# Linear cross-attention plus an SVD-factored feed-forward block over 32 batches

A Trainium2 kernel in raw Bass, and a series of changes to it. Each change is traced through the code, then its result is given.

The kernel takes the 32 batches as 16 pairs, and each pair passes through a software pipeline of steps with eight slots each. Steps -1 to 2 and 13 to 15 are written out, and a `Fori` loop covers steps 3 to 12. SP issues the loads and stores, PE does the matmuls and transposes into eight named PSUM banks, ACT does exponentials and copies, DVE does maxima, sums and splits, and the pool does subtractions, powers and products. In the first steps the `prep` runs and `w_eff` also build the weight matrices in banks that the pipeline uses later, counted by `prep_mm` (PE has filled a bank) and `prep_sb` (DVE has read it). All order between engines comes from counting semaphores, waited for in the pipeline at values computed from the pair and the slot, and in the setup at fixed values.

## The inputs

The reference program's inputs, by name, type and shape:

~~~text
x: float32 [32, 64, 512]
ctx_4096: float32 [32, 64, 512]
L0_xattn_Wq: float32 [512, 64]
L0_xattn_Wk: float32 [512, 64]
L0_xattn_Wv: float32 [512, 64]
L0_xattn_Wo: float32 [64, 512]
L0_xattn_bo: float32 [64]
L0_xattn_g: float32 [1, 64, 1]
L0_ffn_U_top: float32 [512, 64]
L0_ffn_S_top: float32 [64]
L0_ffn_Vh_top: float32 [64, 512]
L0_ffn_U_tail: float32 [512, 448]
L0_ffn_S_tail: float32 [448]
L0_ffn_Vh_tail: float32 [448, 512]
L0_ffn_U_tail_r: float32 [512, 4]
L0_ffn_S_tail_r: float32 [4]
L0_ffn_Vh_tail_r: float32 [4, 512]
L0_ffn_alpha: float32 [64]
L0_ffn_beta: float32 [64]
L0_ffn_D: float32 [4]
L0_ffn_R: float32 [4, 4]
L0_ffn_bias: float32 [512]
~~~

## The kernel

This version passes the check below.

~~~python
from contextlib import ExitStack
import concourse.bass as bass
from concourse import mybir
ALU = mybir.AluOpType
ACT = mybir.ActivationFunctionType
AX = mybir.AxisListType
F32 = mybir.dt.float32
F32R = mybir.dt.float32r
P = 128
BATCH, C, N = 32, 64, 512
HEADS, DH = 8, 64
HID = HEADS * DH
PAIRS = BATCH // 2
TILES = HID // P
CHUNKS = N // P
U = 2 * TILES
R_TOP, R_INT = 64, 4
R_TAIL = N - R_TOP
SCALE = float(DH) ** -0.5
LN_EPS = 1e-5
NORM_EPS = 1e-12
BANK = 512
N_PREP = 15
def xattn_ffn(nc, x, ctx, Wq, Wk, Wv, Wo, bo, g, U_top, S_top, Vh_top, U_tail, S_tail, Vh_tail,
              U_tail_r, S_tail_r, Vh_tail_r, alpha, beta, D, R, bias, out):
    es = ExitStack()
    with es:
        def sb(name, shape, dt=F32):
            return es.enter_context(nc.sbuf_tensor(name, shape, dt))
        def sem(name):
            return es.enter_context(nc.semaphore(name))
        def bank(name):
            return es.enter_context(nc.psum_tensor(name, [P, BANK], F32))
        ps_kl = bank("ps_kl")
        ps_ql = bank("ps_ql")
        ps_kt = bank("ps_kt")
        ps_qt = bank("ps_qt")
        ps_m = bank("ps_m")
        ps_o = bank("ps_o")
        ps_x0 = bank("ps_x0")
        ps_x1 = bank("ps_x1")
        prep_banks = 2 * [ps_o, ps_ql, ps_qt, ps_x0] + [ps_o, ps_ql, ps_qt] + [ps_o, ps_x0, ps_o, ps_o]
        ident = sb("ident", [P, P])
        ident_r = sb("ident_r", [P, P], F32R)
        batch_of = sb("batch_of", [P, 2])
        minus_half = sb("minus_half", [P, 2 * CHUNKS])
        U_sb = sb("U_sb", [P, 4, N])
        Ur_sb = sb("Ur_sb", [P, 4, R_INT])
        UT_hi = sb("UT_hi", [P, 4, N], F32R)
        UT_lo = sb("UT_lo", [P, 4, N], F32R)
        Vh_sb = sb("Vh_sb", [P, 4, N])
        Vh_hi = sb("Vh_hi", [P, 4, N], F32R)
        Vh_lo = sb("Vh_lo", [P, 4, N], F32R)
        Vhr_sb = sb("Vhr_sb", [R_INT, N])
        R_sb = sb("R_sb", [R_INT, R_INT])
        s_col = sb("s_col", [P, 4])
        head_col = sb("head_col", [R_TOP, 4])
        tail_col = sb("tail_col", [R_INT, 3])
        BmT = sb("BmT", [R_INT, N])
        RBmT = sb("RBmT", [R_INT, N])
        Wff_hi = sb("Wff_hi", [P, 4, N], F32R)
        Wff_lo = sb("Wff_lo", [P, 4, N], F32R)
        Wq_dup = sb("Wq_dup", [P, TILES, 2 * C])
        Wk_dup = sb("Wk_dup", [P, TILES, 2 * C])
        WqT_hi = sb("WqT_hi", [P, HID], F32R)
        WqT_lo = sb("WqT_lo", [P, HID], F32R)
        WkT_hi = sb("WkT_hi", [P, HID], F32R)
        WkT_lo = sb("WkT_lo", [P, HID], F32R)
        Wv_sb = sb("Wv_sb", [P, TILES, C])
        Wo_sb = sb("Wo_sb", [C, HID])
        WoT = sb("WoT", [P, TILES, C])
        VO = sb("VO", [P, HEADS, 2, C])
        g_col = sb("g_col", [P, 1])
        g8 = sb("g8", [P, 1])
        bo_col = sb("bo_col", [P, 1])
        bias_bc = sb("bias_bc", [P, N])
        xin = sb("xin", [P, N])
        cin = sb("cin", [P, N])
        xres = sb("xres", [P, N])
        xhat = sb("xhat", [P, N])
        x_hi = sb("x_hi", [P, N], F32R)
        x_lo = sb("x_lo", [P, N], F32R)
        c_hi = sb("c_hi", [P, N], F32R)
        c_lo = sb("c_lo", [P, N], F32R)
        xs = [sb(f"xs{i}", [P, 2, N], F32R) for i in range(2)]
        cs = [sb(f"cs{i}", [P, 2, N], F32R) for i in range(2)]
        ctxT = [sb(f"ctxT{i}", [P, CHUNKS, P]) for i in range(2)]
        st1 = sb("st1", [P, 6])
        mv1 = sb("mv1", [P, 2])
        var1 = sb("var1", [P, 1])
        rstd1 = sb("rstd1", [P, 1])
        nm_k = sb("nm_k", [P, U])
        sum_k = [sb(f"sum_k{i}", [P, TILES, 2]) for i in range(2)]
        rk = sb("rk", [P, TILES, 2])
        ek = [sb(f"ek{i}", [P, N]) for i in range(2)]
        ekT = [sb(f"ekT{i}", [P, CHUNKS, P]) for i in range(4)]
        nm_q = [sb(f"nm_q{i}", [P, HEADS], F32R) for i in range(2)]
        eq = [sb(f"eq{i}", [P, HEADS, DH]) for i in range(4)]
        sum_q = [sb(f"sum_q{i}", [P, HEADS]) for i in range(4)]
        rq = [sb(f"rq{i}", [P, HEADS]) for i in range(4)]
        qn = [sb(f"qn{i}", [P, HEADS, DH]) for i in range(4)]
        qT = [sb(f"qT{i}", [P, TILES, P]) for i in range(8)]
        M_sb = sb("M_sb", [P, HID])
        G_sb = [sb(f"G_sb{i}", [P, TILES, 2, C]) for i in range(2)]
        o_sb = sb("o_sb", [P, N])
        o_sq = sb("o_sq", [P, N])
        ssq_c = sb("ssq_c", [P, CHUNKS, 2])
        rnorm = sb("rnorm", [P, CHUNKS, 2])
        on_sb = sb("on_sb", [P, N])
        x1 = sb("x1", [P, N])
        x1b = sb("x1b", [P, N])
        st2 = sb("st2", [P, 6])
        mv2 = sb("mv2", [P, 2])
        var2 = sb("var2", [P, 1])
        rstd2 = sb("rstd2", [P, 1])
        x1hat = sb("x1hat", [P, N])
        zT_hi = sb("zT_hi", [P, 4, P], F32R)
        zT_lo = sb("zT_lo", [P, 4, P], F32R)
        y = sb("y", [P, N])
        wk_in = sem("wk_in")
        wq_in = sem("wq_in")
        wo_in = sem("wo_in")
        u_in = sem("u_in")
        v_in = sem("v_in")
        b_in = sem("b_in")
        vh_hi, vh_lo = sem("vh_hi"), sem("vh_lo")
        const_a = sem("const_a")
        prep_col = sem("prep_col")
        prep_mm = sem("prep_mm")
        prep_sb = sem("prep_sb")
        prep_hi = sem("prep_hi")
        xin_in, cin_in, xres_in = sem("xin_in"), sem("cin_in"), sem("xres_in")
        x_mv, x_var, x_rs, x_hat = sem("x_mv"), sem("x_var"), sem("x_rs"), sem("x_hat")
        x_hi_ok, x_lo_ok, c_hi_ok, c_lo_ok = sem("x_hi_ok"), sem("x_lo_ok"), sem("c_hi_ok"), sem("c_lo_ok")
        xs_in, cs_in = sem("xs_in"), sem("cs_in")
        k_logits, k_max, k_exp = sem("k_logits"), sem("k_max"), sem("k_exp")
        k_tr, k_trsb = sem("k_tr"), sem("k_trsb")
        ctx_tr, ctx_trsb = sem("ctx_tr"), sem("ctx_trsb")
        m_done, m_sb, rk_ok = sem("m_done"), sem("m_sb"), sem("rk_ok")
        g_done, g_sb = sem("g_done"), sem("g_sb")
        q_logits, q_max, q_shift, q_exp = sem("q_logits"), sem("q_max"), sem("q_shift"), sem("q_exp")
        q_sum, q_rec, q_norm, q_tr, q_trsb = sem("q_sum"), sem("q_rec"), sem("q_norm"), sem("q_tr"), sem("q_trsb")
        o_done, o_ok, sq_ok, ssq_done = sem("o_done"), sem("o_ok"), sem("sq_ok"), sem("ssq_done")
        ssq_ok, rn_ok, rn_bc = sem("ssq_ok"), sem("rn_ok"), sem("rn_bc")
        on_ok, x1_ok, x1b_ok = sem("on_ok"), sem("x1_ok"), sem("x1b_ok")
        z_mv, z_var, z_rs, z_ok = sem("z_mv"), sem("z_var"), sem("z_rs"), sem("z_ok")
        z_tr, z_hi, z_lo = sem("z_tr"), sem("z_hi"), sem("z_lo")
        ffn_done, y_ok, y_out = sem("ffn_done"), sem("y_ok"), sem("y_out")
        x_d = x.rearrange("(q b) c n -> q (b c) n", b=2)
        ctx_d = ctx.rearrange("(q b) c n -> q (b c) n", b=2)
        out_d = out.rearrange("(q b) c n -> q (b c) n", b=2)
        def wait(eng, s, value):
            if isinstance(value, int) and value <= 0:
                return
            eng.wait_ge(s, value)
        def upto(count, last=PAIRS):
            return min(count, last) if isinstance(count, int) else count
        def on(q):
            return not isinstance(q, int) or 0 <= q < PAIRS
        def steps(eng, step):
            for p in range(-1, 3):
                step(p, p % 2)
            with eng.Fori(1, PAIRS // 2 - 2) as i:
                step(2 * i + 1, 1)
                step(2 * i + 2, 0)
            for p in range(PAIRS - 3, PAIRS):
                step(p, p % 2)
        Y, Z, L = PAIRS - 3, PAIRS - 2, PAIRS - 1
        first_runs = {(-1, 0): (1, 2), (-1, 1): (3, 4), (-1, 2): (5, 6), (-1, 3): (7, 8), (-1, 4): (9, 10)}
        w_eff_runs = {(-1, 5): (0, 0), (-1, 6): (0, 1), (-1, 7): (1, 0), (0, 0): (1, 1),
                      (0, 1): (2, 0), (0, 2): (2, 1), (0, 4): (3, 0), (0, 5): (3, 1)}
        block = es.enter_context(nc.Block())
        U_LOADS, V_LOADS, B_LOADS = 13, 4, 5
        @block.sync
        def _(sp):
            def load(dst, src, s):
                sp.dma_start(dst, src).then_inc(s, 16)
            def col(v):
                return v.rearrange("(n a) -> n a", a=1)
            def load_cin(q):
                wait(sp, c_lo_ok, q)
                wait(sp, c_hi_ok, q)
                wait(sp, ctx_tr, q)
                sp.dma_start(cin[:], ctx_d[q]).then_inc(cin_in, 16)
            def load_xin(q):
                wait(sp, x_hat, q)
                sp.dma_start(xin[:], x_d[q]).then_inc(xin_in, 16)
            def stack(q, par, hi, lo, hi_ok, lo_ok, dst, landed):
                wait(sp, hi_ok, q + 1)
                wait(sp, lo_ok, q + 1)
                for b in range(2):
                    sp.dma_start(dst[par][0:C, b, :].bitcast(F32), hi[b * C:(b + 1) * C, :].bitcast(F32)).then_inc(landed, 16)
                    sp.dma_start(dst[par][C:P, b, :].bitcast(F32), lo[b * C:(b + 1) * C, :].bitcast(F32)).then_inc(landed, 16)
            def load_twice(dst, src, s):
                for d in range(2):
                    load(dst[:, :, d * C:(d + 1) * C], src.rearrange("(t p) c -> p t c", p=P), s)
            load(cin[:], ctx_d[0], cin_in)
            load_twice(Wk_dup, Wk, wk_in)
            load(xin[:], x_d[0], xin_in)
            load_twice(Wq_dup, Wq, wq_in)
            load(Wo_sb[:], Wo, wo_in)
            stack(0, 0, c_hi, c_lo, c_hi_ok, c_lo_ok, cs, cs_in)
            load(Wv_sb[:], Wv.rearrange("(t p) c -> p t c", p=P), wo_in)
            load(U_sb[:, :, 0:R_TOP], U_top.rearrange("(t p) r -> p t r", p=P), u_in)
            load(U_sb[:, :, R_TOP:N], U_tail.rearrange("(t p) r -> p t r", p=P), u_in)
            load(head_col[:, 0:1], col(S_top), u_in)
            load(head_col[:, 1:2], col(alpha), u_in)
            load(head_col[:, 2:3], col(beta), u_in)
            load(s_col[R_TOP:P, 0:1], col(S_tail[0:P - R_TOP]), u_in)
            for t in range(1, 4):
                load(s_col[:, t:t + 1], col(S_tail[t * P - R_TOP:(t + 1) * P - R_TOP]), u_in)
            load(tail_col[:, 0:1], col(S_tail_r), u_in)
            load(tail_col[:, 1:2], col(D), u_in)
            load(Ur_sb[:], U_tail_r.rearrange("(t p) r -> p t r", p=P), u_in)
            load(R_sb[:], R, u_in)
            load(Vh_sb[0:R_TOP, 0, :], Vh_top, v_in)
            load(Vh_sb[R_TOP:P, 0, :], Vh_tail[0:P - R_TOP, :], v_in)
            load(Vh_sb[:, 1:4, :], Vh_tail[P - R_TOP:R_TAIL, :].rearrange("(t p) i -> p t i", p=P), v_in)
            load(Vhr_sb[:], Vh_tail_r, v_in)
            for b in range(2):
                load(bo_col[b * C:(b + 1) * C, :], col(bo), b_in)
                load(g_col[b * C:(b + 1) * C, :], g[0], b_in)
            load(bias_bc[:], bias.rearrange("(a n) -> a n", a=1).to_broadcast([P, N]), b_in)
            def step(p, par):
                if on(p + 2):
                    load_cin(p + 2)
                    load_xin(p + 2)
                if on(p + 1):
                    stack(p + 1, 1 - par, x_hi, x_lo, x_hi_ok, x_lo_ok, xs, xs_in)
                if on(p + 2):
                    stack(p + 2, par, c_hi, c_lo, c_hi_ok, c_lo_ok, cs, cs_in)
                if on(p - 3):
                    store(p - 3)
                if on(p - 1):
                    load_xres(p - 1)
            def store(q):
                sp.wait_ge(y_ok, q + 1)
                sp.dma_start(out_d[q], y[:]).then_inc(y_out, 16)
            def load_xres(q):
                wait(sp, x1_ok, q)
                sp.dma_start(xres[:], x_d[q]).then_inc(xres_in, 16)
            steps(sp, step)
            store(Y)
            load_xres(L)
            store(Z)
            store(L)
            sp.wait_ge(y_out, 16 * PAIRS)
        @block.gpsimd
        def _(pool):
            pool.memset(ident[:], 0.0).then_inc(const_a, 1)
            pool.memset(batch_of[:], 0.0).then_inc(const_a, 1)
            pool.memset(minus_half[:], -0.5).then_inc(const_a, 1)
            pool.wait_ge(const_a, 3)
            pool.affine_select(out=ident[:], in_=ident[:], compare_op=ALU.not_equal, fill=1.0, base=0,
                               pattern=[[-1, P]], channel_multiplier=1).then_inc(const_a, 1)
            for b in range(2):
                pool.wait_ge(const_a, 4 + b)
                pool.memset(batch_of[b * C:(b + 1) * C, b:b + 1], 1.0).then_inc(const_a, 1)
            pool.wait_ge(const_a, 6)
            def c_low(q):
                pool.wait_ge(c_hi_ok, q + 1)
                wait(pool, cs_in, 64 * q)
                pool.tensor_tensor(c_lo[:], cin[:], c_hi[:], ALU.subtract).then_inc(c_lo_ok, 1)
            def x_low(q):
                pool.wait_ge(x_hi_ok, q + 1)
                wait(pool, xs_in, 64 * q)
                pool.tensor_tensor(x_lo[:], xhat[:], x_hi[:], ALU.subtract).then_inc(x_lo_ok, 1)
            c_low(0)
            def x_rstd(q):
                pool.wait_ge(x_var, q + 1)
                pool.tensor_tensor(rstd1[:], var1[:], minus_half[:, 0:1], ALU.pow).then_inc(x_rs, 1)
            def norm(q, u):
                v = U * q + u
                pool.wait_ge(q_rec, v + 1)
                wait(pool, q_tr, v - 3)
                pool.tensor_tensor(qn[u % 4][:], eq[u % 4][:], rq[u % 4][:].unsqueeze(2).to_broadcast([P, HEADS, DH]),
                                   ALU.mult).then_inc(q_norm, 1)
            def norm_pow(q):
                pool.wait_ge(ssq_ok, q + 1)
                pool.tensor_tensor(rnorm[:], ssq_c[:], minus_half[:].rearrange("p (j b) -> p j b", b=2),
                                   ALU.pow).then_inc(rn_ok, 1)
            def z_rstd(q):
                pool.wait_ge(z_var, q + 1)
                pool.tensor_tensor(rstd2[:], var2[:], minus_half[:, 0:1], ALU.pow).then_inc(z_rs, 1)
            def x1_bias(q):
                pool.wait_ge(x1_ok, q + 1)
                wait(pool, y_ok, q)
                pool.tensor_tensor(x1b[:], x1[:], bias_bc[:], ALU.add).then_inc(x1b_ok, 1)
            def o_square(q):
                pool.wait_ge(o_ok, q + 1)
                wait(pool, ssq_done, q)
                pool.tensor_tensor(o_sq[:], o_sb[:], o_sb[:], ALU.mult).then_inc(sq_ok, 1)
            def step(p, par):
                for u in range(U):
                    if u > 0 and on(p):
                        norm(p, u - 1)
                    if u == 0 and on(p - 1):
                        norm(p - 1, U - 1)
                    if u == 0 and on(p + 1):
                        x_rstd(p + 1)
                    if u == 1 and on(p - 2):
                        norm_pow(p - 2)
                    if u == 2 and on(p + 1):
                        x_low(p + 1)
                    if u == 3 and on(p + 2):
                        c_low(p + 2)
                    if u == 4 and on(p - 2):
                        z_rstd(p - 2)
                    if u == 6 and on(p - 2):
                        x1_bias(p - 2)
                    if u == 7 and on(p - 1):
                        o_square(p - 1)
                    if isinstance(p, int) and p == -1 and u in (3, 4):
                        for k in (2 * u - 6, 2 * u - 5):
                            pool.wait_ge(vh_hi, k + 1)
                            pool.tensor_tensor(Vh_lo[:, k, :], Vh_sb[:, k, :], Vh_hi[:, k, :],
                                               ALU.subtract).then_inc(vh_lo, 1)
                if isinstance(p, int) and p == 0:
                    pool.wait_ge(b_in, 16 * B_LOADS)
            steps(pool, step)
            norm(L, U - 1)
            norm_pow(Z)
            z_rstd(Z)
            o_square(L)
            x1_bias(Z)
            norm_pow(L)
            z_rstd(L)
            x1_bias(L)
        @block.tensor
        def _(pe):
            def prep(n):
                run, landed, loads, needs = prep_runs[n]
                pe.wait_ge(landed, 16 * loads)
                before = [m + 1 for m in range(n) if prep_banks[m] is prep_banks[n]]
                wait(pe, prep_sb, max([needs] + before))
                run(prep_banks[n]).then_inc(prep_mm, 1)
            def transposes(tiles):
                def run(ps):
                    at = 0
                    for src, rows, cols in tiles:
                        last = pe.transpose(ps[0:cols, at:at + rows], src, ident[0:rows, 0:rows])
                        at += rows
                    return last
                return run
            def wo_wv(half):
                def run(ps):
                    r = slice(half * DH, (half + 1) * DH)
                    for b in range(2):
                        for t in range(TILES):
                            last = pe.matmul(ps[b * C:(b + 1) * C, t * C:(t + 1) * C], Wv_sb[r, t, :], WoT[r, t, :],
                                             start=True, stop=True)
                    return last
                return run
            def w_eff(i, half):
                n = N_PREP - 4 + i
                ps = prep_banks[n]
                if half == 0:
                    wait(pe, prep_sb, max(m + 1 for m in range(n) if prep_banks[m] is ps))
                for k in (2 * half, 2 * half + 1):
                    pe.wait_ge(vh_lo, k + 1)
                    pe.wait_ge(prep_sb, 6 + k)
                    for v, w in ((Vh_hi, UT_hi), (Vh_lo, UT_hi), (Vh_hi, UT_lo)):
                        pe.matmul(ps[:], v[:, k, i * P:(i + 1) * P], w[:, k, :], start=(k == 0 and v is Vh_hi and w is UT_hi),
                                  stop=False)
                if half:
                    pe.wait_ge(prep_sb, 11)
                    pe.matmul(ps[:], Vhr_sb[:, i * P:(i + 1) * P], RBmT[:], start=False, stop=True).then_inc(prep_mm, 1)
            prep_runs = [
                (transposes([(Wk_dup[:, t, :], P, P) for t in range(TILES)]), wk_in, 2, 0),
                (transposes([(Wq_dup[:, t, :], P, P) for t in range(TILES)]), wq_in, 2, 0),
                (transposes([(Wo_sb[:, t * P:(t + 1) * P], C, P) for t in range(TILES)]), wo_in, 2, 0),
                (wo_wv(0), wo_in, 2, 3),
                (wo_wv(1), wo_in, 2, 3),
                *[(transposes([(U_sb[:, t, k * P:(k + 1) * P], P, P) for t in range(4)]), u_in, U_LOADS, 0)
                  for k in range(4)],
                (transposes([(Ur_sb[:, t, :], P, R_INT) for t in range(4)]), u_in, U_LOADS, 0),
                (lambda ps: pe.matmul(ps[0:R_INT, :], R_sb[:], BmT[:], start=True, stop=True), u_in, U_LOADS, 10),
            ]
            assert len(prep_runs) == N_PREP - 4
            pe.wait_ge(const_a, 6)
            prep(0)
            pe.wait_ge(prep_sb, 1)
            def k_front(q, u, par):
                t, b = u // 2, u % 2
                v = U * q + u
                if u == 0:
                    pe.wait_ge(cs_in, 64 * (q + 1))
                wait(pe, k_exp, v)
                for w in (WkT_hi, WkT_lo):
                    last = pe.matmul(ps_kl[:], w[:, t * P:(t + 1) * P], cs[par][:, b, :],
                                     start=(w is WkT_hi), stop=(w is WkT_lo))
                last.then_inc(k_logits, 1)
            def k_back(q, u):
                v = U * q + u
                pe.wait_ge(k_exp, v + 1)
                wait(pe, k_trsb, v)
                for j in range(CHUNKS):
                    last = pe.transpose(ps_kt[:, j * P:(j + 1) * P], ek[u % 2][:, j * P:(j + 1) * P], ident[:])
                last.then_inc(k_tr, 1)
            def k_product(q, t, half, par):
                if half == 0:
                    pe.wait_ge(k_trsb, U * q + 2 * t + 2)
                    if t == 0:
                        pe.wait_ge(ctx_trsb, q + 1)
                        wait(pe, m_sb, q)
                for j in (2 * half, 2 * half + 1):
                    for b in range(2):
                        last = pe.matmul(ps_m[b * C:(b + 1) * C, t * P:(t + 1) * P],
                                         ctxT[par][:, j, b * C:(b + 1) * C], ekT[(2 * t + b) % 4][:, j, :],
                                         start=(j == 0), stop=(j == CHUNKS - 1))
                if half:
                    last.then_inc(m_done, 1)
            def ctx_transpose(q):
                pe.wait_ge(cin_in, 16 * (q + 1))
                wait(pe, z_lo, q - 3)
                wait(pe, ctx_trsb, q)
                for j in range(CHUNKS):
                    last = pe.transpose(ps_x1[:, j * P:(j + 1) * P], cin[:, j * P:(j + 1) * P], ident[:])
                last.then_inc(ctx_tr, 1)
            def g_product(q):
                pe.wait_ge(m_sb, q + 1)
                wait(pe, g_sb, q)
                wait(pe, y_ok, q - 2)
                for t in range(TILES):
                    for s in range(2):
                        at = t * P + s * DH
                        last = pe.matmul(ps_x0[s * DH:(s + 1) * DH, t * P:(t + 1) * P], M_sb[:, at:at + DH],
                                         VO[:, 2 * t + s, :, :], start=True, stop=True)
                last.then_inc(g_done, 1)
            def q_front(q, u, par):
                j, b = u // 2, u % 2
                v = U * q + u
                if u == 0:
                    pe.wait_ge(xs_in, 64 * (q + 1))
                wait(pe, q_exp, v)
                for w in (WqT_hi, WqT_lo):
                    last = pe.matmul(ps_ql[:], xs[par][:, b, j * P:(j + 1) * P], w[:],
                                     start=(w is WqT_hi), stop=(w is WqT_lo))
                last.then_inc(q_logits, 1)
            def q_sub(q, u):
                pe.wait_ge(q_max, U * q + u + 1)
                pe.matmul(ps_ql[:], ident_r[:], nm_q[u % 2][:].unsqueeze(2).to_broadcast([P, HEADS, DH]),
                          start=False, stop=True, skip_group_check=True).then_inc(q_shift, 1)
            def q_back(q, u):
                v = U * q + u
                pe.wait_ge(q_norm, v + 1)
                wait(pe, q_trsb, v)
                for t in range(TILES):
                    last = pe.transpose(ps_qt[:, t * P:(t + 1) * P], qn[u % 4][:, 2 * t:2 * t + 2, :], ident[:])
                last.then_inc(q_tr, 1)
            def o_product(q, j, half, par):
                if half == 0:
                    pe.wait_ge(q_trsb, U * q + 2 * j + 2)
                    if j == 0:
                        pe.wait_ge(g_sb, q + 1)
                        wait(pe, o_ok, q)
                for t in (2 * half, 2 * half + 1):
                    for b in range(2):
                        last = pe.matmul(ps_o[b * C:(b + 1) * C, j * P:(j + 1) * P], G_sb[par][:, t, b, :],
                                         qT[2 * j + b][:, t, :], start=(t == 0), stop=(t == TILES - 1))
                if half:
                    last.then_inc(o_done, 1)
            def ssq(q, ps=ps_x1):
                pe.wait_ge(sq_ok, q + 1)
                if ps is ps_x1:
                    pe.wait_ge(ctx_trsb, upto(q + 4))
                    wait(pe, z_lo, q)
                for j in range(CHUNKS):
                    last = pe.matmul(ps[:, 2 * j:2 * j + 2], o_sq[:, j * P:(j + 1) * P], batch_of[:],
                                     start=True, stop=True)
                last.then_inc(ssq_done, 1)
            def norm_rows(q, ps=ps_x1):
                pe.wait_ge(rn_ok, q + 1)
                for j in range(CHUNKS):
                    for b in range(2):
                        last = pe.matmul(ps[b * C:(b + 1) * C, j * P:(j + 1) * P],
                                         rnorm[:, j, b:b + 1].to_broadcast([P, C]), ident[:], start=True, stop=True)
                last.then_inc(rn_bc, 1)
            def z_transpose(q, ps=ps_x1):
                pe.wait_ge(z_ok, q + 1)
                for i in range(4):
                    last = pe.transpose(ps[:, i * P:(i + 1) * P], x1hat[:, i * P:(i + 1) * P], ident[:])
                last.then_inc(z_tr, 1)
            def ffn(q, half, ps=ps_x0):
                if half == 0:
                    pe.wait_ge(z_lo, q + 1)
                    if ps is ps_x0:
                        pe.wait_ge(g_sb, upto(q + 3))
                        wait(pe, y_ok, q)
                for i in (2 * half, 2 * half + 1):
                    for z, w in ((zT_hi, Wff_hi), (zT_lo, Wff_hi), (zT_hi, Wff_lo)):
                        last = pe.matmul(ps[:], z[:, i, :], w[:, i, :], start=(i == 0 and z is zT_hi and w is Wff_hi),
                                         stop=(i == 3 and w is Wff_lo))
                if half:
                    last.then_inc(ffn_done, 1)
            def step(p, par):
                for u in range(U):
                    if u == 1 and on(p - 2):
                        ssq(p - 2)
                    if on(p):
                        q_front(p, u, par)
                    if on(p + 1):
                        k_front(p + 1, u, 1 - par)
                    if u > 0 and on(p + 1):
                        k_back(p + 1, u - 1)
                    if u == 0 and on(p):
                        k_back(p, U - 1)
                    if u == 0 and on(p + 1):
                        ctx_transpose(p + 1)
                    if on(p):
                        q_sub(p, u)
                    if u >= 3 and on(p + 1):
                        k_product(p + 1, (u - 3) // 2, (u - 3) % 2, 1 - par)
                    if u < 3 and on(p):
                        k_product(p, (u + 5) // 2, (u + 5) % 2, par)
                    if u == 6 and on(p - 2):
                        z_transpose(p - 2)
                    if u > 1 and on(p):
                        q_back(p, u - 2)
                    if u < 2 and on(p - 1):
                        q_back(p - 1, U - 2 + u)
                    if u in (1, 2) and on(p - 3):
                        ffn(p - 3, u - 1)
                    if u == 4 and on(p):
                        if isinstance(p, int) and p == 0:
                            pe.wait_ge(prep_sb, 13)
                        g_product(p)
                    if u == 7 and on(p):
                        if isinstance(p, int) and p == 0:
                            pe.wait_ge(prep_sb, N_PREP)
                        o_product(p, 0, 0, par)
                    if u < 7 and on(p - 1):
                        o_product(p - 1, (u + 1) // 2, (u + 1) % 2, 1 - par)
                    if u == 2 and on(p - 2):
                        norm_rows(p - 2)
                    if isinstance(p, int):
                        for n in first_runs.get((p, u), ()):
                            prep(n)
                        if (p, u) in w_eff_runs:
                            w_eff(*w_eff_runs[p, u])
                if isinstance(p, int) and p == -1:
                    pe.wait_ge(prep_sb, N_PREP - 4)
            steps(pe, step)
            q_back(L, U - 2)
            ssq(Z)
            ffn(Y, 0)
            ffn(Y, 1)
            o_product(L, 0, 1, L % 2)
            o_product(L, 1, 0, L % 2)
            o_product(L, 1, 1, L % 2)
            q_back(L, U - 1)
            norm_rows(Z)
            for j in (2, 3):
                for half in range(2):
                    o_product(L, j, half, L % 2)
            z_transpose(Z)
            ssq(L, ps_kl)
            norm_rows(L, ps_kl)
            ffn(Z, 0)
            ffn(Z, 1)
            z_transpose(L, ps_kt)
            ffn(L, 0, ps_m)
            ffn(L, 1, ps_m)
        @block.scalar
        def _(act):
            def k_exponent(q, u, par):
                t, b = u // 2, u % 2
                v = U * q + u
                act.wait_ge(k_max, v + 1)
                wait(act, k_tr, v - 1)
                if u == 0:
                    wait(act, rk_ok, q - 1)
                act.activation(ek[u % 2][:], ps_kl[:], ACT.Exp, bias=nm_k[:, u:u + 1],
                               accum_out=sum_k[par][:, t, b:b + 1]).then_inc(k_exp, 1)
            def k_copy(q, u):
                v = U * q + u
                act.wait_ge(k_tr, v + 1)
                wait(act, m_done, 4 * q + u // 2 - 1)
                act.activation(ekT[u % 4][:], ps_kt[:], ACT.Copy).then_inc(k_trsb, 1)
            def q_exponent(q, u):
                v = U * q + u
                act.wait_ge(q_shift, v + 1)
                wait(act, q_norm, v - 3)
                act.activation(eq[u % 4][:], ps_ql[:], ACT.Exp).then_inc(q_exp, 1)
            def q_copy(q, u):
                v = U * q + u
                act.wait_ge(q_tr, v + 1)
                wait(act, o_done, 4 * (q - 1) + u // 2 + 1)
                act.activation(qT[u][:], ps_qt[:], ACT.Copy).then_inc(q_trsb, 1)
            def o_bias(q):
                act.wait_ge(o_done, 4 * (q + 1))
                wait(act, on_ok, q)
                wait(act, sq_ok, q)
                act.activation(o_sb[:], ps_o[:], ACT.Identity, bias=bo_col[:]).then_inc(o_ok, 1)
            def z_high(q, ps=ps_x1):
                act.wait_ge(z_tr, q + 1)
                wait(act, ffn_done, q)
                act.activation(zT_hi[:], ps[:], ACT.Copy).then_inc(z_hi, 1)
            def step(p, par):
                for u in range(U):
                    if u == 7 and on(p - 1):
                        o_bias(p - 1)
                    if u > 0 and on(p + 1):
                        k_copy(p + 1, u - 1)
                    if u == 0 and on(p):
                        k_copy(p, U - 1)
                    if u == 0 and on(p + 1):
                        act.wait_ge(ctx_tr, p + 2)
                        wait(act, m_done, 4 * p)
                        act.activation(ctxT[1 - par][:], ps_x1[:], ACT.Copy).then_inc(ctx_trsb, 1)
                    if on(p + 1):
                        k_exponent(p + 1, u, 1 - par)
                    if on(p):
                        q_exponent(p, u)
                    if u > 1 and on(p):
                        q_copy(p, u - 2)
                    if u < 2 and on(p - 1):
                        q_copy(p - 1, U - 2 + u)
                    if u == 6 and on(p - 2):
                        z_high(p - 2)
                    if isinstance(p, int) and p == -1 and u in (2, 3):
                        act.wait_ge(v_in, 16 * V_LOADS)
                        for k in (2 * u - 4, 2 * u - 3):
                            act.activation(Vh_hi[:, k, :], Vh_sb[:, k, :], ACT.Copy).then_inc(vh_hi, 1)
                if isinstance(p, int) and p == 0:
                    act.wait_ge(b_in, 16 * B_LOADS)
            steps(act, step)
            q_copy(L, U - 2)
            q_copy(L, U - 1)
            o_bias(L)
            z_high(Z)
            z_high(L, ps_kt)
        @block.vector
        def _(dve):
            def c_high(q):
                dve.wait_ge(cin_in, 16 * (q + 1))
                wait(dve, cs_in, 64 * q)
                dve.tensor_copy(c_hi[:], cin[:]).then_inc(c_hi_ok, 1)
            def x_stats(q):
                dve.wait_ge(xin_in, 16 * (q + 1))
                dve.bn_stats(st1[:], xin[:])
                dve.drain()
                dve.bn_aggr(mv1[:], st1[:]).then_inc(x_mv, 1)
                dve.wait_ge(x_mv, q + 1)
                dve.tensor_scalar(var1[:], mv1[:, 1:2], LN_EPS, None, ALU.add).then_inc(x_var, 1)
            def x_normal(q):
                dve.wait_ge(x_rs, q + 1)
                wait(dve, x_lo_ok, q)
                dve.tensor_scalar(xhat[:], xin[:], mv1[:, 0:1], rstd1[:], ALU.subtract, ALU.mult).then_inc(x_hat, 1)
            def x_high(q):
                dve.wait_ge(x_hat, q + 1)
                wait(dve, xs_in, 64 * q)
                dve.tensor_copy(x_hi[:], xhat[:]).then_inc(x_hi_ok, 1)
            n_hi = [0]
            def split(ps, hi, lo):
                dve.tensor_copy(hi, ps).then_inc(prep_hi, 1)
                n_hi[0] += 1
                dve.wait_ge(prep_hi, n_hi[0])
                return dve.tensor_tensor(lo, ps, hi, ALU.subtract)
            def split_scaled(ps, hi, lo, s):
                dve.tensor_scalar(hi, ps, s, None, ALU.mult).then_inc(prep_hi, 1)
                n_hi[0] += 1
                dve.wait_ge(prep_hi, n_hi[0])
                return dve.scalar_tensor_tensor(out=lo, in0=ps, scalar=s, in1=hi, op0=ALU.mult, op1=ALU.subtract)
            def prep(n):
                dve.wait_ge(prep_mm, n + 1)
                prep_runs[n](prep_banks[n]).then_inc(prep_sb, 1)
            def vo_block(ps, half):
                for b in range(2):
                    r = slice(b * C, (b + 1) * C)
                    last = dve.tensor_scalar(VO[:].rearrange("p (t s) a o -> p t s a o", s=2)[r, :, half, b, :],
                                             ps[r, 0:TILES * C].rearrange("p (t o) -> p t o", t=TILES),
                                             SCALE, None, ALU.mult)
                return last
            prep_runs = [
                lambda ps: split(ps[:], WkT_hi[:], WkT_lo[:]),
                lambda ps: split(ps[:], WqT_hi[:], WqT_lo[:]),
                lambda ps: dve.tensor_copy(WoT[:], ps[:, 0:TILES * C].rearrange("p (t o) -> p t o", t=TILES)),
                lambda ps: vo_block(ps, 0),
                lambda ps: vo_block(ps, 1),
                *[lambda ps, k=k: split_scaled(ps[:], UT_hi[:, k, :], UT_lo[:, k, :], s_col[:, k:k + 1])
                  for k in range(4)],
                lambda ps: dve.tensor_scalar(BmT[:], ps[0:R_INT, :], tail_col[:, 1:2], None, ALU.mult),
                lambda ps: dve.tensor_copy(RBmT[:], ps[0:R_INT, :]),
                *[lambda ps, i=i: split(ps[:], Wff_hi[:, i, :], Wff_lo[:, i, :]) for i in range(4)],
            ]
            def scale_columns():
                dve.wait_ge(u_in, 16 * U_LOADS)
                dve.tensor_tensor(head_col[:, 3:4], head_col[:, 0:1], head_col[:, 1:2], ALU.mult).then_inc(prep_col, 1)
                dve.wait_ge(prep_col, 3)
                dve.tensor_tensor(head_col[:, 1:2], head_col[:, 3:4], head_col[:, 2:3], ALU.add).then_inc(prep_col, 1)
                dve.wait_ge(prep_col, 4)
                dve.tensor_scalar(s_col[0:R_TOP, 0:1], head_col[:, 1:2], 0.0, None, ALU.max).then_inc(prep_col, 1)
                dve.tensor_scalar(tail_col[:, 2:3], tail_col[:, 1:2], 0.0, None, ALU.max).then_inc(prep_col, 1)
                dve.wait_ge(prep_col, 6)
                dve.tensor_tensor(tail_col[:, 1:2], tail_col[:, 0:1], tail_col[:, 2:3], ALU.mult).then_inc(prep_col, 1)
                dve.wait_ge(prep_col, 7)
            dve.memset(VO[:], 0.0).then_inc(prep_col, 1)
            c_high(0)
            dve.wait_ge(const_a, 4)
            dve.tensor_copy(ident_r[:], ident[:]).then_inc(prep_col, 1)
            dve.wait_ge(prep_col, 2)
            prep(0)
            def k_maximum(q, u):
                dve.wait_ge(k_logits, U * q + u + 1)
                dve.tensor_reduce(nm_k[:, u:u + 1], ps_kl[:], AX.X, ALU.max, negate=True).then_inc(k_max, 1)
            def q_maximum(q, u):
                dve.wait_ge(q_logits, U * q + u + 1)
                dve.tensor_reduce(nm_q[u % 2][:], ps_ql[:].rearrange("p (h d) -> p h d", h=HEADS), AX.X, ALU.max,
                                  negate=True).then_inc(q_max, 1)
            def q_total(q, u):
                v = U * q + u
                dve.wait_ge(q_exp, v + 1)
                dve.tensor_reduce(sum_q[u % 4][:], eq[u % 4][:], AX.X, ALU.add).then_inc(q_sum, 1)
                dve.wait_ge(q_sum, v + 1)
                dve.reciprocal(rq[u % 4][:], sum_q[u % 4][:]).then_inc(q_rec, 1)
            def ssq_clamp(q, ps=ps_x1):
                dve.wait_ge(ssq_done, q + 1)
                dve.tensor_scalar(ssq_c[:], ps[:, 0:2 * CHUNKS].rearrange("p (j b) -> p j b", b=2),
                                  NORM_EPS ** 2, None, ALU.max).then_inc(ssq_ok, 1)
            def o_normal(q, ps=ps_x1):
                dve.wait_ge(rn_bc, q + 1)
                dve.tensor_tensor(on_sb[:], ps[:], o_sb[:], ALU.mult).then_inc(on_ok, 1)
            def residual(q):
                dve.wait_ge(on_ok, q + 1)
                dve.wait_ge(xres_in, 16 * (q + 1))
                wait(dve, x1b_ok, q)
                dve.scalar_tensor_tensor(out=x1[:], in0=on_sb[:], scalar=g8[:], in1=xres[:], op0=ALU.mult,
                                         op1=ALU.add).then_inc(x1_ok, 1)
                dve.wait_ge(x1_ok, q + 1)
                dve.bn_stats(st2[:], x1[:])
                dve.drain()
                dve.bn_aggr(mv2[:], st2[:]).then_inc(z_mv, 1)
                dve.wait_ge(z_mv, q + 1)
                dve.tensor_scalar(var2[:], mv2[:, 1:2], LN_EPS, None, ALU.add).then_inc(z_var, 1)
            def z_normal(q):
                dve.wait_ge(z_rs, q + 1)
                dve.tensor_scalar(x1hat[:], x1[:], mv2[:, 0:1], rstd2[:], ALU.subtract, ALU.mult).then_inc(z_ok, 1)
            def z_low(q, ps=ps_x1):
                dve.wait_ge(z_hi, q + 1)
                dve.tensor_tensor(zT_lo[:], ps[:].rearrange("p (i s) -> p i s", i=4), zT_hi[:],
                                  ALU.subtract).then_inc(z_lo, 1)
            def y_sum(q, ps=ps_x0):
                dve.wait_ge(ffn_done, q + 1)
                dve.wait_ge(x1b_ok, q + 1)
                wait(dve, y_out, 16 * q)
                dve.tensor_tensor(y[:], ps[:], x1b[:], ALU.add).then_inc(y_ok, 1)
            def step(p, par):
                for u in range(U):
                    if on(p):
                        q_maximum(p, u)
                    if on(p + 1):
                        k_maximum(p + 1, u)
                    if u > 0 and on(p):
                        q_total(p, u - 1)
                    if u == 0 and on(p - 1):
                        q_total(p - 1, U - 1)
                    if u == 0 and on(p + 1):
                        x_stats(p + 1)
                    if u == 1 and on(p - 2):
                        ssq_clamp(p - 2)
                    if u == 1 and on(p + 1):
                        x_normal(p + 1)
                        x_high(p + 1)
                    if u == 2 and on(p + 2):
                        c_high(p + 2)
                    if u == 2 and on(p):
                        dve.wait_ge(m_done, 4 * (p + 1))
                        dve.tensor_copy(M_sb[:], ps_m[:]).then_inc(m_sb, 1)
                        dve.reciprocal(rk[:], sum_k[par][:]).then_inc(rk_ok, 1)
                    if u == 3 and on(p - 3):
                        y_sum(p - 3)
                    if u == 3 and on(p - 2):
                        o_normal(p - 2)
                    if u == 4 and on(p - 2):
                        residual(p - 2)
                    if u == 5 and on(p):
                        dve.wait_ge(rk_ok, p + 1)
                        dve.wait_ge(g_done, p + 1)
                        wait(dve, o_done, 4 * (p - 1))
                        dve.tensor_tensor(G_sb[par][:], ps_x0[:].rearrange("p (t b o) -> p t b o", t=TILES, b=2),
                                          rk[:].unsqueeze(3).to_broadcast([P, TILES, 2, C]), ALU.mult).then_inc(g_sb, 1)
                    if u == 5 and on(p - 2):
                        z_normal(p - 2)
                    if u == 7 and on(p - 2):
                        z_low(p - 2)
                    if isinstance(p, int):
                        for n in first_runs.get((p, u), ()):
                            if n == 5:
                                scale_columns()
                            prep(n)
                        if w_eff_runs.get((p, u), (0, 0))[1]:
                            prep(N_PREP - 4 + w_eff_runs[p, u][0])
                if isinstance(p, int) and p == 0:
                    dve.wait_ge(b_in, 16 * B_LOADS)
                    dve.tensor_scalar(g8[:], g_col[:], float(C) ** 0.5, None, ALU.mult).then_inc(prep_col, 1)
                    dve.wait_ge(prep_col, 8)
            steps(dve, step)
            q_total(L, U - 1)
            ssq_clamp(Z)
            y_sum(Y)
            o_normal(Z)
            residual(Z)
            z_normal(Z)
            ssq_clamp(L, ps_kl)
            z_low(Z)
            o_normal(L, ps_kl)
            residual(L)
            z_normal(L)
            y_sum(Z)
            z_low(L, ps_kt)
            y_sum(L, ps_m)
_INS = ['x', 'ctx_4096', 'L0_xattn_Wq', 'L0_xattn_Wk', 'L0_xattn_Wv', 'L0_xattn_Wo', 'L0_xattn_bo', 'L0_xattn_g',
        'L0_ffn_U_top', 'L0_ffn_S_top', 'L0_ffn_Vh_top', 'L0_ffn_U_tail', 'L0_ffn_S_tail', 'L0_ffn_Vh_tail',
        'L0_ffn_U_tail_r', 'L0_ffn_S_tail_r', 'L0_ffn_Vh_tail_r', 'L0_ffn_alpha', 'L0_ffn_beta', 'L0_ffn_D',
        'L0_ffn_R', 'L0_ffn_bias']
_OUTS = [((32, 64, 512), 'float32')]
def kernel(**inputs):
    import numpy as _np
    import concourse.bacc as _bacc
    from concourse import mybir as _mybir
    from concourse.bass_utils import run_bass_kernel_spmd as _run
    nc = _bacc.Bacc("TRN2", target_bir_lowering=False, num_devices=1)
    arrays, args = {}, []
    for name in _INS:
        a = _np.ascontiguousarray(inputs[name])
        arrays[f"in_{name}_dram"] = a
        args.append(nc.dram_tensor(f"in_{name}_dram", a.shape, _mybir.dt.from_np(a.dtype), kind="ExternalInput").ap())
    for i, (shape, dtype) in enumerate(_OUTS):
        dt = _mybir.dt.from_np(_np.dtype(dtype))
        args.append(nc.dram_tensor(f"out_{i}_dram", shape, dt, kind="ExternalOutput").ap())
    xattn_ffn(nc, *args)
    r = _run(nc, [arrays], core_ids=[0])
    got = tuple(r.results[0][f"out_{i}_dram"] for i in range(len(_OUTS)))
    return got[0]
~~~

## The check

Each version is built for the chip and then run in the instruction-level simulator with its race detector on. The run must end, and the outputs must be finite and agree with the reference within bounds. A version can fail by a data race (a PSUM bank conflict among them), a semaphore race, a deadlock, NaN or inf, wrong values, a read of memory that it has not written, or a refusal by the build. The simulator fills memory that was never written with NaN and refuses most reads of bytes that still belong to an earlier tile.

## Change 1, to the kernel above

~~~diff
--- before.py
+++ after.py
@@ -302,7 +302,7 @@
                         norm_pow(p - 2)
                     if u == 2 and on(p + 1):
                         x_low(p + 1)
-                    if u == 3 and on(p + 2):
+                    if u == 3 and on(p + 2) and on(p):
                         c_low(p + 2)
                     if u == 4 and on(p - 2):
                         z_rstd(p - 2)
@@ -310,20 +310,21 @@
                         x1_bias(p - 2)
                     if u == 7 and on(p - 1):
                         o_square(p - 1)
-                    if isinstance(p, int) and p == -1 and u in (3, 4):
-                        for k in (2 * u - 6, 2 * u - 5):
-                            pool.wait_ge(vh_hi, k + 1)
-                            pool.tensor_tensor(Vh_lo[:, k, :], Vh_sb[:, k, :], Vh_hi[:, k, :],
-                                               ALU.subtract).then_inc(vh_lo, 1)
+                    if isinstance(p, int) and p == -1 and u == 5:
+                        c_low(1)
+                    if isinstance(p, int) and p == -1 and 2 <= u < 6:
+                        k = u - 2
+                        pool.wait_ge(vh_hi, k + 1)
+                        pool.tensor_tensor(Vh_lo[:, k, :], Vh_sb[:, k, :], Vh_hi[:, k, :],
+                                           ALU.subtract).then_inc(vh_lo, 1)
                 if isinstance(p, int) and p == 0:
                     pool.wait_ge(b_in, 16 * B_LOADS)
             steps(pool, step)
             norm(L, U - 1)
             norm_pow(Z)
             z_rstd(Z)
-            o_square(L)
+            norm_pow(L)
             x1_bias(Z)
-            norm_pow(L)
             z_rstd(L)
             x1_bias(L)
         @block.tensor
~~~

The change delays `c_low(1)` on the pool engine, spreads the four `Vh_lo` subtractions over four slots, and in the pool tail drops `o_square(L)` and moves `norm_pow(L)` ahead of `x1_bias(Z)`. Two things are to be checked: whether every wait on `vh_lo` and `c_lo_ok` can be met in the new pool order, and whether `o_sq` and `sq_ok` are supplied for `ssq(L, ps_kl)`.

In the step with `p` = -1 the pool runs `Vh_lo` blocks 0, 1 and 2 in slots 2, 3 and 4, and in slot 5 `c_low(1)` followed by block 3. `c_low(1)` needs `c_hi_ok` at 2, from DVE's `c_high(1)` in slot 2, which waits for `cin_in` and `cs_in` and not for `vh_lo`. PE first waits on `vh_lo` in `w_eff(0, 0)` at slot 5 and asks for 4 in slot 6. `c_low(2)` to `c_low(15)` stay in steps 0 to 13. These waits are all met.

Only `o_square` adds to `sq_ok`. The step calls it for pairs 0 to 14, so the count ends at 15, while `ssq(L, ps_kl)` with `L` = 15 asks for 16. PE stops there and `ssq_done` stays at 15.

DVE's `ssq_clamp(L, ps_kl)` wants 16, so the pool parks in `norm_pow(L)`. The scalar engine parks in `z_high(L, ps_kt)`, whose transpose stands behind PE's stop. `y_sum(Z)` is never reached, `y_ok` stays at 14, and SP's `store(Z)` waits for 15.

Verdict: it deadlocks.

Result: the version deadlocked.

~~~text
DeadlockException: Deadlock detected!
simulate(): machine quiescent with 44 timeline(s) still parked — deadlock:
  core 0 I-293: parked on SemWait { wait: SyncWait { sync_type: semaphore, id: 165, ant_name: Some("y_ok"), wait_mode: sem_ge_imm, wait_value: Some(15), wait_reg: None }, receive_overhead_ns: 0 }
  core 0 I-3254: parked on DeviceAcquire { device: Engine { engine: PE, component: WAIT_STAGE }, role: OTHER, parts: DeviceParts { mask: 65535, mode: 0 } }
  core 0 I-3254: parked on SemWait { wait: SyncWait { sync_type: semaphore, id: 149, ant_name: Some("sq_ok"), wait_mode: sem_ge_imm, wait_value: Some(16), wait_reg: None }, receive_overhead_ns: 29 }
  core 0 I-3255: parked on DeviceAcquire { device: Engine { engine: PE, component: WAIT_STAGE }, role: OTHER, parts: DeviceParts { mask: 65535, mode: 0 } }
[cut]
~~~

## Change 2, to the kernel above

~~~diff
--- before.py
+++ after.py
@@ -166,7 +166,7 @@
             for p in range(PAIRS - 3, PAIRS):
                 step(p, p % 2)
         Y, Z, L = PAIRS - 3, PAIRS - 2, PAIRS - 1
-        first_runs = {(-1, 0): (1, 2), (-1, 1): (3, 4), (-1, 2): (5, 6), (-1, 3): (7, 8), (-1, 4): (9, 10)}
+        first_runs = {(-1, 0): (3, 4), (-1, 2): (5, 6), (-1, 3): (7, 8), (-1, 4): (9,), (-1, 5): (10,)}
         w_eff_runs = {(-1, 5): (0, 0), (-1, 6): (0, 1), (-1, 7): (1, 0), (0, 0): (1, 1),
                       (0, 1): (2, 0), (0, 2): (2, 1), (0, 4): (3, 0), (0, 5): (3, 1)}
         block = es.enter_context(nc.Block())
@@ -302,7 +302,7 @@
                         norm_pow(p - 2)
                     if u == 2 and on(p + 1):
                         x_low(p + 1)
-                    if u == 3 and on(p + 2):
+                    if u == 3 and on(p + 2) and on(p):
                         c_low(p + 2)
                     if u == 4 and on(p - 2):
                         z_rstd(p - 2)
@@ -315,15 +315,16 @@
                             pool.wait_ge(vh_hi, k + 1)
                             pool.tensor_tensor(Vh_lo[:, k, :], Vh_sb[:, k, :], Vh_hi[:, k, :],
                                                ALU.subtract).then_inc(vh_lo, 1)
+                if isinstance(p, int) and p == -1:
+                    c_low(1)
                 if isinstance(p, int) and p == 0:
                     pool.wait_ge(b_in, 16 * B_LOADS)
             steps(pool, step)
             norm(L, U - 1)
             norm_pow(Z)
             z_rstd(Z)
-            o_square(L)
+            norm_pow(L)
             x1_bias(Z)
-            norm_pow(L)
             z_rstd(L)
             x1_bias(L)
         @block.tensor
@@ -378,7 +379,8 @@
             ]
             assert len(prep_runs) == N_PREP - 4
             pe.wait_ge(const_a, 6)
-            prep(0)
+            for n in range(3):
+                prep(n)
             pe.wait_ge(prep_sb, 1)
             def k_front(q, u, par):
                 t, b = u // 2, u % 2
@@ -507,7 +509,7 @@
                         k_back(p, U - 1)
                     if u == 0 and on(p + 1):
                         ctx_transpose(p + 1)
-                    if on(p):
+                    if on(p) and on(p + 1):
                         q_sub(p, u)
                     if u >= 3 and on(p + 1):
                         k_product(p + 1, (u - 3) // 2, (u - 3) % 2, 1 - par)
@@ -519,6 +521,8 @@
                         q_back(p, u - 2)
                     if u < 2 and on(p - 1):
                         q_back(p - 1, U - 2 + u)
+                    if on(p) and not on(p + 1):
+                        q_sub(p, u)
                     if u in (1, 2) and on(p - 3):
                         ffn(p - 3, u - 1)
                     if u == 4 and on(p):
@@ -542,19 +546,20 @@
                     pe.wait_ge(prep_sb, N_PREP - 4)
             steps(pe, step)
             q_back(L, U - 2)
-            ssq(Z)
-            ffn(Y, 0)
-            ffn(Y, 1)
             o_product(L, 0, 1, L % 2)
             o_product(L, 1, 0, L % 2)
             o_product(L, 1, 1, L % 2)
+            ssq(Z)
             q_back(L, U - 1)
+            o_product(L, 2, 0, L % 2)
+            o_product(L, 2, 1, L % 2)
             norm_rows(Z)
-            for j in (2, 3):
-                for half in range(2):
-                    o_product(L, j, half, L % 2)
+            o_product(L, 3, 0, L % 2)
+            o_product(L, 3, 1, L % 2)
+            ssq(L, ps_kl)
+            ffn(Y, 0)
+            ffn(Y, 1)
             z_transpose(Z)
-            ssq(L, ps_kl)
             norm_rows(L, ps_kl)
             ffn(Z, 0)
             ffn(Z, 1)
@@ -628,6 +633,9 @@
             q_copy(L, U - 2)
             q_copy(L, U - 1)
             o_bias(L)
+            act.wait_ge(o_ok, L + 1)
+            act.wait_ge(ssq_done, L)
+            act.activation(o_sq[:], o_sb[:], ACT.Square).then_inc(sq_ok, 1)
             z_high(Z)
             z_high(L, ps_kt)
         @block.vector
@@ -700,7 +708,8 @@
             dve.wait_ge(const_a, 4)
             dve.tensor_copy(ident_r[:], ident[:]).then_inc(prep_col, 1)
             dve.wait_ge(prep_col, 2)
-            prep(0)
+            for n in range(3):
+                prep(n)
             def k_maximum(q, u):
                 dve.wait_ge(k_logits, U * q + u + 1)
                 dve.tensor_reduce(nm_k[:, u:u + 1], ps_kl[:], AX.X, ALU.max, negate=True).then_inc(k_max, 1)
@@ -751,6 +760,14 @@
                         q_maximum(p, u)
                     if on(p + 1):
                         k_maximum(p + 1, u)
+                    if isinstance(p, int):
+                        slot = (p, u - 1) if u else (p - 1, U - 1)
+                        for n in first_runs.get(slot, ()):
+                            if n == 5:
+                                scale_columns()
+                            prep(n)
+                        if w_eff_runs.get(slot, (0, 0))[1]:
+                            prep(N_PREP - 4 + w_eff_runs[slot][0])
                     if u > 0 and on(p):
                         q_total(p, u - 1)
                     if u == 0 and on(p - 1):
@@ -762,7 +779,7 @@
                     if u == 1 and on(p + 1):
                         x_normal(p + 1)
                         x_high(p + 1)
-                    if u == 2 and on(p + 2):
+                    if u == 2 and on(p + 2) and on(p):
                         c_high(p + 2)
                     if u == 2 and on(p):
                         dve.wait_ge(m_done, 4 * (p + 1))
@@ -784,13 +801,8 @@
                         z_normal(p - 2)
                     if u == 7 and on(p - 2):
                         z_low(p - 2)
-                    if isinstance(p, int):
-                        for n in first_runs.get((p, u), ()):
-                            if n == 5:
-                                scale_columns()
-                            prep(n)
-                        if w_eff_runs.get((p, u), (0, 0))[1]:
-                            prep(N_PREP - 4 + w_eff_runs[p, u][0])
+                    if isinstance(p, int) and p == -1 and u == 5:
+                        c_high(1)
                 if isinstance(p, int) and p == 0:
                     dve.wait_ge(b_in, 16 * B_LOADS)
                     dve.tensor_scalar(g8[:], g_col[:], float(C) ** 0.5, None, ALU.mult).then_inc(prep_col, 1)
@@ -798,11 +810,11 @@
             steps(dve, step)
             q_total(L, U - 1)
             ssq_clamp(Z)
-            y_sum(Y)
             o_normal(Z)
             residual(Z)
             z_normal(Z)
             ssq_clamp(L, ps_kl)
+            y_sum(Y)
             z_low(Z)
             o_normal(L, ps_kl)
             residual(L)
~~~

The change moves early `prep` runs, shifts DVE's side one slot later, delays `c_high(1)` and `c_low(1)`, reorders the tail and moves the last square to the scalar engine. Two things are to be checked: whether every `prep_sb` wait on PE is met by a DVE `prep` not itself waiting on later PE work, and whether the tail's waits on `sq_ok`, `ssq_ok` and `y_ok` form no cycle.

PE's runs 0 to 2 wait only for loads, and DVE's runs 0 to 2 bring `prep_sb` to 3 for runs 3 and 4 in slot 0. DVE then takes each slot's runs one slot later, behind `k_maximum(p + 1, u)`, whose `k_front(p + 1, u)` stands before the `prep` and `w_eff` runs in PE's slot. Runs 3 and 4 give 5 in slot 1, for PE's runs 7 and 8 in slot 3. Run 5 gives 6 in slot 3, for run 9 in slot 4. Run 9 gives 10 in slot 5, where PE's run 10 stands behind `k_front(0, 5)`. Run 10 gives 11 in slot 6 for `w_eff(0, 1)`. Runs 11 to 14 fall in DVE slots (-1, 7), (0, 1), (0, 3) and (0, 6); PE wants 12 at (0, 1), 14 at (0, 4) and 15 at (0, 7).

In the tail every `o_product` and `norm_rows(Z)` precede `ssq(L, ps_kl)`. So `o_bias(L)` gets `o_done` 64 and `on_ok` 15, and the square adds the sixteenth `sq_ok`. `ssq_clamp(L, ps_kl)` then frees `norm_pow(L)`. `ffn(Y, 1)` feeds `y_sum(Y)`, whose `y_ok` 14 frees `x1_bias(Z)` before `residual(L)` needs it. In step 15 `q_sub(15, u)` now follows `q_back`, whose `q_norm` and `q_trsb` counts come from earlier slots. No wait points back.

Verdict: it passes the check.

Result: the version passed the check.

## Change 3, on top of change 2

~~~diff
--- before.py
+++ after.py
@@ -302,7 +302,7 @@
                         norm_pow(p - 2)
                     if u == 2 and on(p + 1):
                         x_low(p + 1)
-                    if u == 3 and on(p + 2) and on(p):
+                    if u == 3 and on(p + 2):
                         c_low(p + 2)
                     if u == 4 and on(p - 2):
                         z_rstd(p - 2)
@@ -315,8 +315,6 @@
                             pool.wait_ge(vh_hi, k + 1)
                             pool.tensor_tensor(Vh_lo[:, k, :], Vh_sb[:, k, :], Vh_hi[:, k, :],
                                                ALU.subtract).then_inc(vh_lo, 1)
-                if isinstance(p, int) and p == -1:
-                    c_low(1)
                 if isinstance(p, int) and p == 0:
                     pool.wait_ge(b_in, 16 * B_LOADS)
             steps(pool, step)
~~~

The change returns `c_low(1)` on the pool engine from the end of the first step to slot 3 of that step, ahead of the `Vh_lo` subtractions. Two things are to be checked: whether DVE can reach `c_high(1)` in slot 5 without anything the pool issues after `c_low(1)`, and whether `w_eff` on PE still gets its `vh_lo` counts without a cycle of waits.

DVE runs `c_high(1)` at the end of slot 5 of the step with `p` = -1. Ahead of it stand `k_maximum(0, 5)`, fed by `k_front(0, 5)` at the head of PE's slot 5, and `prep(9)`, fed by PE's slot 4. From the pool, the slots up to there need `x_rs` at 1, which `x_rstd(0)` adds in slot 0, and, through `cs_in`, `c_lo_ok` at 1, which `c_low(0)` adds before the first step. `c_high(1)` waits for `cin_in` at 32, and SP's `load_cin(1)` asks for `c_lo_ok`, `c_hi_ok` and `ctx_tr` at 1, all from pair 0. So `c_hi_ok` reaches 2 while the pool stands in slot 3, and `c_low(1)` runs.

PE's first `vh_lo` wait is in `w_eff(0, 0)`, behind `prep(10)` in slot 5. `prep(10)` wants `prep_sb` at 10, which DVE's `prep(9)` supplies ahead of `c_high(1)`. The pool then writes `Vh_lo` blocks 0 and 1 in slot 3 and 2 and 3 in slot 4. `w_eff(0, 0)` takes counts 1 and 2, and `w_eff(0, 1)` takes 3 and 4. DVE needs PE again only at `k_maximum(0, 6)`, after `c_high(1)`, so the chain does not close.

Verdict: it passes the check.

Result: the version passed the check.

## Change 4, on top of change 2

~~~diff
--- before.py
+++ after.py
@@ -166,7 +166,7 @@
             for p in range(PAIRS - 3, PAIRS):
                 step(p, p % 2)
         Y, Z, L = PAIRS - 3, PAIRS - 2, PAIRS - 1
-        first_runs = {(-1, 0): (3, 4), (-1, 2): (5, 6), (-1, 3): (7, 8), (-1, 4): (9,), (-1, 5): (10,)}
+        first_runs = {(-1, 0): (1, 2), (-1, 1): (3, 4), (-1, 2): (5, 6), (-1, 3): (7, 8), (-1, 4): (9, 10)}
         w_eff_runs = {(-1, 5): (0, 0), (-1, 6): (0, 1), (-1, 7): (1, 0), (0, 0): (1, 1),
                       (0, 1): (2, 0), (0, 2): (2, 1), (0, 4): (3, 0), (0, 5): (3, 1)}
         block = es.enter_context(nc.Block())
~~~

The change restores the earlier `first_runs` table, which lists runs 1 and 2 in the first slot and runs 9 and 10 together in slot 4. Two things are to be checked: whether each `prep` run is issued once per engine, so `prep_mm` and `prep_sb` counts name the intended runs, and whether `prep(10)` on PE can wait for `BmT` given the slot where DVE runs `prep(9)`.

PE and DVE each run `prep(n)` for 0 to 2 before the loop, and `(-1, 0): (1, 2)` makes both repeat runs 1 and 2. PE's second `prep(1)` finds `wq_in` at 32 already. Run 1 is the first user of `ps_ql` in `prep_banks`, so `before` is empty, `needs` is 0, and `wait` returns at once.

DVE's first run 1 reads `ps_ql` in `split`; the subtraction into `WqT_lo` takes `prep_sb` to 2. Of DVE's own counts PE has passed only `pe.wait_ge(prep_sb, 1)`, the end of run 0, and slot 0's waits on `cs_in` and `cin_in` reach back no further than `c_high(0)`. Nothing orders the second transposes into `ps_ql` after that read. The Trainium skill's page on PSUM states that such accesses to one bank and quadrant raise an error and corrupt reads.

The repeats also shift the counts by two. DVE's tenth increment is run 7, in its slot 4, so PE's `prep(10)` passes before run 9 writes `BmT` in slot 5. That unwritten read lies in PE's slot 4; the bank conflict in slot 0 is met first.

Verdict: it fails with a data race.

Result: the version failed with a data race.

~~~text
PsumBankConflict: PSUM bank conflict (core 0): PE WRITE(ps_ql) and the earlier DVE READ(ps_ql) both use PSUM bank 1, partitions 0-31, and nothing orders them: the earlier instruction is DVE instruction #7 and engine PE is only synchronized with DVE instructions through #5. Two engines may not access one 2048-byte PSUM bank within the same 32-partition quadrant at the same time, reads included and whether or not their bytes overlap (here partitions 0-127 on DVE and 0-127 on PE): the bank is one single-ported RAM per partition and the hardware does not arbitrate. On trn2 the NEFF runs to completion and NRT reports TRAINIUM_NC_ERROR_TYPE_PSUM_COLLISION (NRT_EXEC_COMPLETED_WITH_ERR, code 1004), a colliding read can return corrupted data and a colliding Activation or DVE write is mostly dropped; measured for every pairing of a PE write, an Activation read or write and a DVE read or write in one block, clean across quadrants and across banks. Order the two with a semaphore wait, or put them on different banks. (neuron-cc's scheduler fences such pairs, in a pass concourse does not run; Tile serializes the accesses to each PSUM bank.)
[cut]
~~~

## Change 5, to the kernel above

~~~diff
--- before.py
+++ after.py
@@ -627,7 +627,12 @@
             steps(act, step)
             q_copy(L, U - 2)
             q_copy(L, U - 1)
-            o_bias(L)
+            act.wait_ge(o_done, 4 * (L + 1))
+            act.wait_ge(x_lo_ok, L + 1)
+            act.activation(xhat[:], ps_o[:], ACT.Identity, bias=bo_col[:]).then_inc(o_ok, 1)
+            act.wait_ge(o_ok, L + 1)
+            act.wait_ge(ssq_done, L)
+            act.activation(o_sq[:], xhat[:], ACT.Square).then_inc(sq_ok, 1)
             z_high(Z)
             z_high(L, ps_kt)
         @block.vector
@@ -657,11 +662,6 @@
                 n_hi[0] += 1
                 dve.wait_ge(prep_hi, n_hi[0])
                 return dve.tensor_tensor(lo, ps, hi, ALU.subtract)
-            def split_scaled(ps, hi, lo, s):
-                dve.tensor_scalar(hi, ps, s, None, ALU.mult).then_inc(prep_hi, 1)
-                n_hi[0] += 1
-                dve.wait_ge(prep_hi, n_hi[0])
-                return dve.scalar_tensor_tensor(out=lo, in0=ps, scalar=s, in1=hi, op0=ALU.mult, op1=ALU.subtract)
             def prep(n):
                 dve.wait_ge(prep_mm, n + 1)
                 prep_runs[n](prep_banks[n]).then_inc(prep_sb, 1)
@@ -678,9 +678,9 @@
                 lambda ps: dve.tensor_copy(WoT[:], ps[:, 0:TILES * C].rearrange("p (t o) -> p t o", t=TILES)),
                 lambda ps: vo_block(ps, 0),
                 lambda ps: vo_block(ps, 1),
-                *[lambda ps, k=k: split_scaled(ps[:], UT_hi[:, k, :], UT_lo[:, k, :], s_col[:, k:k + 1])
-                  for k in range(4)],
+                *[lambda ps, k=k: split(ps[:], UT_hi[:, k, :], UT_lo[:, k, :]) for k in range(3)],
                 lambda ps: dve.tensor_scalar(BmT[:], ps[0:R_INT, :], tail_col[:, 1:2], None, ALU.mult),
+                lambda ps: split(ps[:], UT_hi[:, 3, :], UT_lo[:, 3, :]),
                 lambda ps: dve.tensor_copy(RBmT[:], ps[0:R_INT, :]),
                 *[lambda ps, i=i: split(ps[:], Wff_hi[:, i, :], Wff_lo[:, i, :]) for i in range(4)],
             ]
~~~

The change has the scalar engine write the last biased output to `xhat` and its square to `o_sq`, and replaces `split_scaled` with `split` in a reordered DVE `prep_runs`. Two things are to be checked: whether `UT_hi`, `UT_lo` and `BmT` get correctly scaled data from the banks PE filled for them, and whether `o_square(L)` and `o_normal(L)` agree with where the last output lies.

PE's run 8 puts the transposed `U_sb` block 3 into `ps_o`, and run 9 puts the transposed `Ur_sb` into rows 0 to 3 of `ps_ql`. In DVE's list entry 8 is now `BmT` and entry 9 the split into `UT_hi[:, 3, :]`. `BmT` takes four rows of the wrong factor, and block 3 takes four rows of `Ur_sb` plus 124 rows left by run 5. `split` also applies no `s_col`. These wrong values show only when outputs are compared.

In the scalar tail the Identity writes pair 15 to `xhat` and takes `o_ok` to 16; the Square then writes `o_sq` once `ssq_done` is 15. The pool tail keeps `o_square(L)`, which waits for the same two counts and writes the whole of `o_sq`. `o_ok` at 16 orders it behind the Identity, not behind the Square.

So two engines write `o_sq` unordered, a race that stops the run before any comparison. Besides, `o_square(L)` and `o_normal(L)` read `o_sb`, which still holds pair 14.

Verdict: it fails with a data race.

Result: the version failed with a data race.

~~~text
RaceCondition: Single-core race (core 0)
WRITE(o_sq) without proper synchronization with prior op WRITE(o_sq) which is Activation instruction #563, but this WRITE is only synchronized with Activation instructions through #562.
Prior Instruction I-4269 : ACT Activation wait:S[ssq_done]>=15 out=[dt.float32@o_sq_set:[[512, 128], [1, 512]]] in=[dt.float32@xhat_set:[[512, 128], [1, 512]], 0, 1, 0] func=ActivationFunctionType.Square  update:S[sq_ok]++1
Current Instruction I-716 :  PL TensorTensor wait:S[ssq_done]>=15 out=[dt.float32@o_sq_set:[[512, 128], [1, 512]]] in=[dt.float32@o_sb_set:[[512, 128], [1, 512]], dt.float32@o_sb_set:[[512, 128], [1, 512]]] op=AluOpType.mult  update:S[sq_ok]++1
~~~
